# A change to a kernel

A Trainium2 kernel in raw Bass. Each change is traced through the code before it is run; then its result is given, and at the end why.

## The inputs

From the reference program:

~~~python
kernel_name = 'mk_xattn_seq_d1_seqx_r4_edb9d5'
~~~

The reference program's inputs, by name, type and shape:

~~~text
x: float32 [8, 256, 256]
ctx_1024: float32 [8, 256, 256]
mask_BxSxS2_fk0: float32 [8, 256, 256]
L0_xattn_Wq: float32 [256, 256]
L0_xattn_bq: float32 [256]
L0_xattn_Wk: float32 [256, 256]
L0_xattn_bk: float32 [256]
L0_xattn_Wv: float32 [256, 256]
L0_xattn_bv: float32 [256]
L0_xattn_Wo: float32 [256, 256]
L0_xattn_bo: float32 [256]
L0_xattn_Wg: float32 [256, 256]
L0_xattn_bg: float32 [256]
L0_xattn_W1: float32 [1024, 256]
L0_xattn_b1: float32 [1024]
L0_xattn_W2: float32 [256, 1024]
L0_xattn_b2: float32 [256]
L0_xattn_g1: float32 [256]
L0_xattn_be1: float32 [256]
L0_xattn_g2: float32 [256]
L0_xattn_be2: float32 [256]
~~~

## The kernel

This version passes the check below. Parts that the changes do not touch are left out, as marked.

~~~python
from contextlib import ExitStack
import concourse.bass as bass
from concourse import mybir
F32 = mybir.dt.float32
F16 = mybir.dt.float16
BF16 = mybir.dt.bfloat16
ALU = mybir.AluOpType
ACT = mybir.ActivationFunctionType
P = 128
BATCHES, S, D = 8, 256, 256
HEADS = 16
HD = D // HEADS
FF = 1024
NT = S // P
NK = D // P
NF = FF // P
UNITS = NF // 2
# ... lines 18 to 20 left out
SCALE = HD ** -0.5
GROUP = 4
GROUPS = HEADS // GROUP
COLS = P // GROUP
T_LAG = 2
SM_RING = 4
PT_RING = 8
PARTS = 2
STACK = 80
# ... lines 30 to 37 stand in the diff
SLOT_LN1, SLOT_XT = 1, 3
SLOT_Q, SLOT_K = 5, 8
SLOT_X_BIAS = 4
SLOT_ON, SLOT_PROJ_O = 4, 6
SLOT_MASK = 11
SLOT_L2T = 9
# ... lines 44 to 49 stand in the diff
    scratch = nc.dram_tensor("qk_scratch", [2, 2, PARTS, D, S], F16, kind="Internal").ap()
    with ExitStack() as stack:
        def sb(name, shape, dt=F32):
            return stack.enter_context(nc.sbuf_tensor(name, shape, dt))
        def bank(name):
            return stack.enter_context(nc.psum_tensor(name, [P, 512], F32))
        def sem(name):
            return stack.enter_context(nc.semaphore(name))
# ... lines 58 to 65 stand in the diff
        w1_lo = sb("w1_lo", [P, NK, FF], BF16)
        w2_hi = sb("w2_hi", [P, NF, D], F16)
        w2_lo = sb("w2_lo", [P, NF, D], BF16)
# ... lines 69 to 74 stand in the diff
        bv_wide = sb("bv_wide", [P, NK, P])
        minus_half = sb("minus_half", [P, NT])
        bog = sb("bog", [P, D])
        bias_t2 = sb("bias_t2", [P, D])
        x_in = [sb(f"x_in{p}", [P, NT, D]) for p in range(2)]
# ... lines 80 to 82 left out
        xn = sb("xn", [P, NT, D])
        xT = [sb(f"xT{q}", [P, NK, S], F16) for q in range(PARTS)]
        qk_parts = sb("qk_parts", [P, 2, PARTS, NK, S], F16)
        q_stack = [sb(f"q_stack{p}", [STACK, HEADS, S], F16) for p in range(2)]
        k_stack = [sb(f"k_stack{p}", [STACK, HEADS, S], F16) for p in range(2)]
        v_cols = [sb(f"v_cols{p}", [P, NT, HEADS, COLS]) for p in range(2)]
# ... lines 89 to 95 left out
        o_norm = sb("o_norm", [P, NT, HEADS, HD])
# ... lines 97 to 99 left out
        x_res = [sb(f"x_res{p}", [P, NT, D]) for p in range(2)]
        x_bias = sb("x_bias", [P, NT, D])
        t2 = sb("t2", [P, NT, D])
        t2_b2 = sb("t2_b2", [P, NT, D])
# ... lines 104 to 106 left out
        tn = sb("tn", [P, NT, D])
        tT = [sb(f"tT{q}", [P, NK, S], F16) for q in range(PARTS)]
        relu32 = sb("relu32", [P, 2, 2, S])
        hid = [sb(f"hid{q}", [P, NF, S], F16) for q in range(PARTS)]
        y = sb("y", [P, NT, D])
        score_bank = [bank(f"score_bank{n}") for n in range(2)]
        turn_bank = [bank(f"turn_bank{n}") for n in range(2)]
        av_bank = bank("av_bank")
        lin = [bank(f"lin{n}") for n in range(3)]
        def halves(t):
            return t[:, :].rearrange("p (h c) -> p h c", h=2)
# ... lines 118 to 125 stand in the diff
        res_loaded = [sem(f"res_loaded{p}") for p in range(2)]
        scratch_written = sem("scratch_written")
# ... lines 128 to 137 stand in the diff
        q_ready, q_hi, q_split = sem("q_ready"), sem("q_hi"), sem("q_split")
        k_ready, k_hi, k_split = sem("k_ready"), sem("k_hi"), sem("k_split")
        v_ready, v_copied = sem("v_ready"), sem("v_copied")
        mask_ready = sem("mask_ready")
        scores_ready, max_done, sub_done = sem("scores_ready"), sem("max_done"), sem("sub_done")
        turned, exp_done, av_ready, av_copied = sem("turned"), sem("exp_done"), sem("av_ready"), sem("av_copied")
        ot_ready, recip_done, o_done = sem("ot_ready"), sem("recip_done"), sem("o_done")
        on_ready, on_hi, on_split = sem("on_ready"), sem("on_hi"), sem("on_split")
        ctx_hi, ctx_split, x_bias_done = sem("ctx_hi"), sem("ctx_split"), sem("x_bias_done")
        proj_ready, t2_done, t2_b2_done = sem("proj_ready"), sem("t2_done"), sem("t2_b2_done")
        st2_done, mv2_done, var2_done = sem("st2_done"), sem("mv2_done"), sem("var2_done")
        rstd2_done, tn_done = sem("rstd2_done"), sem("tn_done")
        l2t_ready, l2t_hi, l2t_split = sem("l2t_ready"), sem("l2t_hi"), sem("l2t_split")
        f1_ready, f1_hi, f1_relu, f1_split = sem("f1_ready"), sem("f1_hi"), sem("f1_relu"), sem("f1_split")
        f2_ready, y_done = sem("f2_ready"), sem("y_done")
# ... lines 153 to 161 left out
            step(BATCHES // 2, 1, False, False, True)
        def batch(tensor, j, p, back):
            return tensor[j + (p - back) // 2, (p - back) % 2]
        def behind(i, h, lag, has_b, has_c):
            return (i - 1, h - lag, has_b) if h >= lag else (i - 2, HEADS + h - lag, has_c)
# ... lines 167 to 180 stand in the diff
                if has_a:
# ... lines 182 to 188 stand in the diff
                        sp.sem_inc(sp_passed, 1)
                    sp.dma_start(mask_in[p][:, :, :], batch(mask_t, j, p, 0)).then_inc(mask_loaded[p], 16)
# ... lines 191 to 213 stand in the diff
                                         ).then_inc(stacked[p], 16)
            run_steps(sp, step)
        @block.tensor
        def _(pe):
            def turn(dst, src):
                for k in range(2):
                    for t in range(2):
                        last = pe.transpose(dst[:, k, t * P:(t + 1) * P], src[:, t, k * P:(k + 1) * P],
                                            ident[:, :])
                return last
            def product(dst, left, right, start, stop, open_group=False):
                pairs = ((0, 0), (1, 0), (0, 1))
                for n, (a, b) in enumerate(pairs):
# ... lines 227 to 252 stand in the diff
                last.then_inc(late_mm, 1)
            def scores(b, h, p):
                if h == 0:
                    pe.wait_ge(stacked[p], nth_of_parity(b, p, 16 * 8))
                if not isinstance(b, int) or b * HEADS + h >= 2:
                    pe.wait_ge(max_done, b * HEADS * NT + (h - 1) * NT)
                for t in range(NT):
                    last = pe.matmul(halves(score_bank[h % 2])[:, t, :], q_stack[p][:, h, t * P:(t + 1) * P],
                                     k_stack[p][:, h, :], start=True, stop=True)
                last.then_inc(scores_ready, 1)
            def turn_scores(b, h):
                pe.wait_ge(sub_done, b * HEADS + h + 1)
                if not isinstance(b, int) or b * HEADS + h >= 2:
                    pe.wait_ge(exp_done, b * HEADS + h - 1)
                turn(halves(turn_bank[h % 2]), masked[:, h % SM_RING, :, :]).then_inc(turned, 1)
            def apply_v(b, g, p):
# ... lines 269 to 271 left out
                if not isinstance(b, int) or b * GROUPS + g >= 1:
                    pe.wait_ge(av_copied, b * GROUPS + g)
                for t in range(NT):
                    for j in range(GROUP):
                        h = g * GROUP + j
                        last = pe.matmul(av_bank[j * COLS:(j + 1) * COLS, 0:S], v_cols[p][:, t, h, :],
                                         probsT[:, h % PT_RING, t, :], start=t == 0, stop=t == NT - 1,
                                         skip_group_check=True)
                last.then_inc(av_ready, 1)
            def project(bank_, w):
                for m in range(NK):
                    for k in range(NK):
                        last = product(halves(bank_)[:, m, :],
                                       [t[:, w, k, m * P:(m + 1) * P] for t in (w_hi, w_lo)],
                                       [xT[0][:, k, :], xT[1][:, k, :]], k == 0, k == NK - 1)
                return last
            def step(j, p, has_a, has_b, has_c):
                i = 2 * j + p
# ... lines 290 to 297 stand in the diff
                    tb, th, present = behind(i, h, T_LAG, has_b, has_c)
                    if present:
                        turn_scores(tb, th)
                    if h % GROUP == T_LAG % GROUP:
                        tb, th, present = behind(i, h, T_LAG + GROUP, has_b, has_c)
# ... lines 303 to 309 stand in the diff
                                last = product(halves(v_bank)[:, t, :],
                                               [z[:, k, t * P:(t + 1) * P] for z in xT],
                                               [w_hi[:, WV, k, :], w_lo[:, WV, k, :]], k == 0, k == NK - 1)
                        last.then_inc(v_ready, 1)
                    if has_c and h in SLOT_OT:
                        u = SLOT_OT.index(h)
# ... lines 316 to 322 left out
                        dst = ot_bank[u][:, :].rearrange("p (t g c) -> p t g c", t=NT, g=2)
                        for g in range(2):
                            for t in range(NT):
                                last = pe.transpose(dst[:, t, g, :],
                                                    oT_wide[:, 2 * u + g, t * P:(t + 1) * P], ident[:, :])
                        last.then_inc(ot_ready, 1)
# ... lines 329 to 335 stand in the diff
                                    [w_hi[:, WG, k, :], w_lo[:, WG, k, :]], t == 0 and k == 0, False,
                                    open_group=True)
                    if has_a and h == SLOT_XT:
                        if isinstance(i, int) and i == 0:
                            pe.wait_ge(eye_in, 16)
                        pe.wait_ge(xn_done, (i + 1) * NT)
# ... lines 342 to 348 stand in the diff
                        turn(halves(on_bank), o_norm[:, :, :, :].rearrange("p t h d -> p t (h d)")
# ... lines 350 to 356 stand in the diff
                        pe.wait_ge(on_split, c + 1)
                        for t in range(NT):
                            for k in range(NK):
                                last = product(halves(proj_bank)[:, t, :], [z[:, k, t * P:(t + 1) * P] for z in oT],
                                               [w_hi[:, WO, k, :], w_lo[:, WO, k, :]], False, k == NK - 1,
# ... lines 362 to 376 stand in the diff
                        if u == 3:
                            pe.wait_ge(f1_relu, c * NF + 2)
                        for half in range(2):
                            m = 2 * u + half
                            for k in range(NK):
                                last = product(halves(f1_bank[u])[:, half, :],
                                               [w[:, k, m * P:(m + 1) * P] for w in (w1_hi, w1_lo)],
                                               [tT[0][:, k, :], tT[1][:, k, :]], k == 0, k == NK - 1)
                        last.then_inc(f1_ready, 1)
                    if has_c and h in SLOT_F2:
# ... lines 387 to 392 stand in the diff
                                    last = product(halves(f2_bank)[:, t, :], [z[:, k, t * P:(t + 1) * P] for z in hid],
                                                   [w2_hi[:, k, :], w2_lo[:, k, :]],
                                                   k == 0 and t == 0, k == NF - 1, open_group=True)
# ... lines 396 to 420 stand in the diff
                c = i - 2
                for h in range(HEADS):
                    tb, th, present = behind(i, h, T_LAG, has_b, has_c)
                    if present:
                        act.wait_ge(turned, tb * HEADS + th + 1)
                        if not isinstance(tb, int) or tb * HEADS + th >= PT_RING:
# ... lines 427 to 429 left out
                    if h % GROUP == T_LAG % GROUP:
                        tb, th, present = behind(i, h, T_LAG + GROUP, has_b, has_c)
                        if present:
                            g = th // GROUP
                            act.wait_ge(av_ready, tb * GROUPS + g + 1)
                            act.copy(oT_wide[:, g, :], av_bank[:, 0:S]).then_inc(av_copied, 1)
                    if has_c and h == SLOT_ON:
                        act.wait_ge(on_ready, c + 1)
                        act.copy(oT[0][:, :, :], halves(on_bank)).then_inc(on_hi, 1)
                    if has_a and h == SLOT_XT:
                        act.wait_ge(xt_ready, i + 1)
                        act.copy(xT[0][:, :, :], halves(xt_bank)).then_inc(xt_hi, 1)
                    for slot, kind, ready, bank_, hi in ((SLOT_Q, 0, q_ready, q_bank, q_hi),
                                                         (SLOT_K, 1, k_ready, k_bank, k_hi)):
# ... lines 444 to 452 stand in the diff
                                               ACT.Identity, bias=bias).then_inc(hi, 1)
                    if has_c and h == SLOT_L2T:
                        act.wait_ge(l2t_ready, c + 1)
                        act.copy(tT[0][:, :, :], halves(l2t_bank)).then_inc(l2t_hi, 1)
                    if has_c and h in SLOT_F1:
                        u = SLOT_F1.index(h)
# ... lines 459 to 461 left out
                        for half in range(2):
                            m = 2 * u + half
                            act.activation(relu32[:, u % 2, half, :], halves(f1_bank[u])[:, half, :], ACT.Relu,
                                           bias=bias_h[:, m:m + 1]).then_inc(f1_relu, 1)
                        act.wait_ge(f1_relu, c * NF + 2 * u + 2)
                        act.copy(hid[0][:, 2 * u:2 * u + 2, :], relu32[:, u % 2, :, :]).then_inc(f1_hi, 1)
                    if has_b and h == SLOT_CTX:
                        act.wait_ge(ctx_loaded[q], nth_of_parity(i - 1, q, 16))
                        act.copy(cT[0][:, :, :], ctx_in[q][:, :, :]).then_inc(ctx_hi, 1)
# ... lines 471 to 479 stand in the diff
                    act.wait_ge(late_done, 1)
                if has_c:
                    act.wait_ge(y_done, c + 1)
                    act.dma_start(batch(out_t, j, p, 2), y[:, :, :]).then_inc(y_free, 16)
            run_steps(act, step)
            act.wait_ge(y_free, (BATCHES + 1) * 16)
        @block.vector
        def _(dve):
            def moments(src, stats, mv, var, sems, b):
# ... lines 489 to 491 left out
                for t in range(NT):
                    dve.wait_ge(st_done, b * NT + t + 1)
                    dve.sem_inc(dve_passed, 1)
                    dve.bn_aggr(mv[:, t, :], stats[:, t, :]).then_inc(mv_done, 1)
                dve.wait_ge(mv_done, (b + 1) * NT)
                dve.tensor_scalar(var[:, :], mv[:, :, 1], EPS, None, ALU.add).then_inc(var_done, 1)
            def normalize(src, mv, rstd, dst, rstd_done, done, b):
                dve.wait_ge(rstd_done, b + 1)
# ... lines 500 to 536 stand in the diff
                dve.wait_ge(hi_sem, count)
                dve.tensor_tensor(dst, halves(bank_), hi, ALU.subtract).then_inc(split, 1)
            def step(j, p, has_a, has_b, has_c):
                i = 2 * j + p
                q = 1 - p
                c = i - 2
                for h in range(HEADS + 1):
                    s = h - 1
                    if has_c and s in SLOT_OT:
                        u = SLOT_OT.index(s)
                        wide = ot_bank[u][:, :].rearrange("p (t h c) -> p t h c", t=NT, c=COLS)
                        heads = slice(u * HEADS // 2, (u + 1) * HEADS // 2)
                        dve.wait_ge(ot_ready, c * 2 + u + 1)
                        dve.reciprocal(recip[:, :, heads], wide[:, :, :, HD]).then_inc(recip_done, 1)
                        dve.wait_ge(recip_done, c * 2 + u + 1)
                        dve.tensor_tensor(o_norm[:, :, heads, :], wide[:, :, :, 0:HD],
                                          recip[:, :, heads].unsqueeze(3).to_broadcast([P, NT, HEADS // 2, HD]),
                                          ALU.mult).then_inc(o_done, 1)
                    if has_c and s == SLOT_ON:
# ... lines 556 to 561 stand in the diff
                        dve.tensor_tensor(t2[:, :, :], halves(proj_bank), x_bias[:, :, :],
                                          ALU.add).then_inc(t2_done, 1)
                        dve.wait_ge(t2_done, c + 1)
                        moments(t2, stats2, mv2, var2, (st2_done, mv2_done, var2_done), c)
                    if has_c and s == SLOT_PROJ_O + 1:
                        normalize(t2, mv2, rstd2, tn, rstd2_done, tn_done, c)
# ... lines 568 to 573 stand in the diff
                                dve.scalar_tensor_tensor(qk_parts[:, kind, 1, m, :], halves(bank_)[:, m, :],
                                                         bias, qk_parts[:, kind, 0, m, :],
                                                         ALU.add, ALU.subtract).then_inc(split, 1)
                    if has_c and s == SLOT_L2T:
                        low_part(tT[1][:, :, :], l2t_bank, tT[0][:, :, :], l2t_hi, c + 1, l2t_split)
                    if has_c and s in SLOT_F1:
                        u = SLOT_F1.index(s)
                        dve.wait_ge(f1_hi, c * UNITS + u + 1)
                        dve.tensor_tensor(hid[1][:, 2 * u:2 * u + 2, :], relu32[:, u % 2, :, :],
                                          hid[0][:, 2 * u:2 * u + 2, :], ALU.subtract).then_inc(f1_split, 1)
                    if has_b and s == SLOT_CTX:
                        dve.wait_ge(ctx_hi, i)
                        dve.tensor_tensor(cT[1][:, :, :], ctx_in[q][:, :, :], cT[0][:, :, :],
                                          ALU.subtract).then_inc(ctx_split, 1)
                    if h < HEADS and has_b:
# ... lines 589 to 593 left out
                        if not isinstance(b, int) or b * HEADS + h >= SM_RING:
                            dve.wait_ge(turned, b * HEADS + h + 1 - SM_RING)
                        dve.sem_inc(dve_passed, 1)
                        for t in range(NT):
                            dve.tensor_tensor_reduce(masked[:, ring, t, :], halves(score_bank[h % 2])[:, t, :],
                                                     mask_bias[q][:, t, :], 1.0, LOWEST, ALU.add, ALU.max,
                                                     top[:, ring, t:t + 1]).then_inc(max_done, 1)
                    if has_a and h == SLOT_LN1 and not (isinstance(i, int) and i == 0):
                        dve.wait_ge(x_loaded[p], nth_of_parity(i, p, 16))
                        moments(x_in[p], stats1, mv1, var1, (st1_done, mv1_done, var1_done), i)
                    if has_a and h == SLOT_LN1 + 1 and not (isinstance(i, int) and i == 0):
                        dve.wait_ge(xt_ready, i)
                        normalize(x_in[p], mv1, rstd1, xn, rstd1_done, xn_done, i)
                    if has_a and h == SLOT_MASK:
                        dve.wait_ge(mask_loaded[p], nth_of_parity(i, p, 16))
                        dve.tensor_scalar(mask_bias[p][:, :, :], mask_in[p][:, :, :], 1.0, MASKED,
                                          ALU.subtract, ALU.mult).then_inc(mask_ready, 1)
                if has_c:
                    dve.wait_ge(f2_ready, c + 1)
# ... lines 613 to 620 stand in the diff
            pool.memset(minus_half[:, :], -0.5).then_inc(half_set, 1)
            def inverse_root(rstd, var, var_done, rstd_done, b):
# ... lines 623 to 644 stand in the diff
                i = 2 * j + p
                c = i - 2
                for h in range(HEADS):
                    sb_, sh, present = behind(i, h, 1, has_b, has_c)
                    if present:
                        ring = sh % SM_RING
                        pool.wait_ge(max_done, (sb_ * HEADS + sh + 1) * NT)
                        pool.tensor_tensor(masked[:, ring, :, :], masked[:, ring, :, :],
                                           top[:, ring, :].unsqueeze(2).to_broadcast([P, NT, S]),
# ... lines 654 to 660 stand in the diff
                        inverse_root(rstd1, var1, var1_done, rstd1_done, i)
                    if has_c and h == SLOT_PROJ_O + 1:
                        inverse_root(rstd2, var2, var2_done, rstd2_done, c)
                    if has_c and h == SLOT_T2_B2:
# ... lines 665 to 672 stand in the diff
    import concourse.bacc as bacc
    from concourse.bass_utils import run_bass_kernel_spmd
    a = {k.replace("L0_xattn_", ""): np.asarray(v) for k, v in inputs.items()}
    def columns(v):
        return v.reshape(-1, P).T
    arrays = {
# ... lines 679 to 682 left out
        "W1T": a["W1"].T, "W2T": a["W2"].T,
        "cols": np.concatenate([columns(a[n]) for n in ("g1", "be1", "bq", "bk", "bv", "g2", "be2", "b1")], axis=1),
        "rows": np.stack([a["bo"], a["bg"], a["b2"]]),
# ... lines 686 to 689 left out
    args = [nc.dram_tensor(k, v.shape, mybir.dt.from_np(v.dtype), kind="ExternalInput").ap()
            for k, v in arrays.items()]
    args.append(nc.dram_tensor("out", (BATCHES, S, D), F32, kind="ExternalOutput").ap())
# ... lines 693 to 695 left out
~~~

## The check

Each version is built for the chip and then run in the instruction-level simulator with its race detector on. The run must end, and the outputs must be finite and agree with the reference within bounds. A version can fail by a data race, a semaphore race, a deadlock, NaN or inf, wrong values, a read of memory that it has not written, or a refusal by the build. The simulator fills memory that was never written with NaN and refuses most reads of bytes that still belong to an earlier tile.

## Change 1, to the kernel above

~~~diff
--- before.py
+++ after.py
@@ -30,8 +30,11 @@
 Q_PARTS = (0, 0, 1, 1)
 K_PARTS = (0, 1, 0, 1)
 C_G1, C_BE1, C_B, C_G2, C_BE2, C_B1 = 0, 2, 4, 10, 12, 14
+H_COL = 8
 N_COLS = 22
-WQ, WK, WV, WO, WG = range(5)
+WQ, WK, WV, WO, WG, W1, W2 = range(7)
+PARTS_DONE = {WQ: NK, WK: 2 * NK, WV: 3 * NK, W1: 4 * NK, WO: 4 * NK + 1, WG: 4 * NK + 2, W2: 4 * NK + 4}
+W2_HALVES = [slice(n * NF // 2, (n + 1) * NF // 2) for n in range(2)]
 SLOT_V = 0
 SLOT_OT = (1, 3)
 SLOT_PROJ_CTX = (1, 2)
@@ -44,6 +47,7 @@
 SLOT_F1 = (10, 11, 12, 13)
 SLOT_F2 = {13: (0,), 14: (1,), 15: (2, 3)}
 SLOT_T2_B2 = 12
+SLOT_OG_PARTS, SLOT_W2_PARTS = 9, (11, 13)
 SLOT_CTX = 13
 def build(nc, x, ctxT, mask, wqT, wkT, wvT, woT, wgT, w1T, w2T, cols, rows, eye, out):
     x_t, mask_t, ctx_t, out_t = (v.rearrange("(j e) (t p) d -> j e p t d", e=2, p=P) for v in (x, mask, ctxT, out))
@@ -58,8 +62,6 @@
         w_raw = sb("w_raw", [P, 5, NK, D])
         w1_raw = sb("w1_raw", [P, NK, FF])
         w2_raw = sb("w2_raw", [P, NF, D])
-        w_scaled = sb("w_scaled", [P, 3, NK, D])
-        w1_scaled = sb("w1_scaled", [P, NK, FF])
         w_hi = sb("w_hi", [P, 5, NK, D], F16)
         w_lo = sb("w_lo", [P, 5, NK, D], BF16)
         w1_hi = sb("w1_hi", [P, NK, FF], F16)
@@ -69,6 +71,7 @@
         col = sb("col", [P, N_COLS])
         row = sb("row", [P, 3, D])
         ident = sb("ident", [P, P])
+        gain_q = sb("gain_q", [P, NK])
         bias_qkv = sb("bias_qkv", [P, 6])
         bias_q = sb("bias_q", [P, 2])
         bias_h = sb("bias_h", [P, NF])
@@ -118,8 +121,10 @@
         v_bank, ot_bank, proj_bank, xt_bank = lin[2], [lin[0], lin[2]], lin[1], lin[0]
         q_bank, on_bank, k_bank, l2t_bank = lin[0], lin[2], lin[0], lin[2]
         f1_bank, f2_bank = [lin[1], lin[0], lin[2], lin[1]], lin[0]
+        first_k_bank = lin[1]
         cols_in, eye_in, rows_in = sem("cols_in"), sem("eye_in"), sem("rows_in")
-        qkv_in, og_in, w1_in, w2_in = sem("qkv_in"), sem("og_in"), sem("w1_in"), sem("w2_in")
+        qkv_in = [sem(f"{n}_in") for n in ("wq", "wk", "wv")]
+        og_in, w1_in, w2_in = sem("og_in"), sem("w1_in"), sem("w2_in")
         x_loaded = [sem(f"x_loaded{p}") for p in range(2)]
         mask_loaded = [sem(f"mask_loaded{p}") for p in range(2)]
         ctx_loaded = [sem(f"ctx_loaded{p}") for p in range(2)]
@@ -128,10 +133,9 @@
         stacked = [sem(f"stacked{p}") for p in range(2)]
         y_free = sem("y_free")
         dve_passed, sp_passed = sem("dve_passed"), sem("sp_passed")
-        w_scaled_done, w_hi_done, w_lo_done = sem("w_scaled_done"), sem("w_hi_done"), sem("w_lo_done")
-        wx_hi_done, wx_lo_done, w1_scaled_done = sem("wx_hi_done"), sem("wx_lo_done"), sem("w1_scaled_done")
+        gain_done, w_hi_done, w_lo_done = sem("gain_done"), sem("w_hi_done"), sem("w_lo_done")
         bias_mm, bias_done, late_mm, late_done = sem("bias_mm"), sem("bias_done"), sem("late_mm"), sem("late_done")
-        zeroed, half_set = sem("zeroed"), sem("half_set")
+        v_zeroed, q_zeroed, k_zeroed, half_set = sem("v_zeroed"), sem("q_zeroed"), sem("k_zeroed"), sem("half_set")
         st1_done, mv1_done, var1_done = sem("st1_done"), sem("mv1_done"), sem("var1_done")
         rstd1_done, xn_done = sem("rstd1_done"), sem("xn_done")
         xt_ready, xt_hi, xt_split = sem("xt_ready"), sem("xt_hi"), sem("xt_split")
@@ -167,14 +171,21 @@
         block = stack.enter_context(nc.Block())
         @block.sync
         def _(sp):
+            def load_weight(n, w, loaded):
+                sp.dma_start(w_raw[:, n, :, :], w.rearrange("(k p) n -> p k n", p=P)).then_inc(loaded, 16)
+            sp.dma_start(x_in[0][:, :, :], x_t[0, 0]).then_inc(x_loaded[0], 16)
             sp.dma_start(col[:, :], cols).then_inc(cols_in, 16)
-            sp.dma_start(x_in[0][:, :, :], x_t[0, 0]).then_inc(x_loaded[0], 16)
-            for n, w in ((WQ, wqT), (WK, wkT), (WV, wvT)):
-                sp.dma_start(w_raw[:, n, :, :], w.rearrange("(k p) n -> p k n", p=P)).then_inc(qkv_in, 16)
+            load_weight(WQ, wqT, qkv_in[WQ])
             sp.dma_start(ident[:, :], eye).then_inc(eye_in, 16)
-            for n, w in ((WO, woT), (WG, wgT)):
-                sp.dma_start(w_raw[:, n, :, :], w.rearrange("(k p) n -> p k n", p=P)).then_inc(og_in, 16)
-            sp.dma_start(row[:, :, :], rows.partition_broadcast(P)).then_inc(rows_in, 16)
+            load_weight(WK, wkT, qkv_in[WK])
+            load_weight(WV, wvT, qkv_in[WV])
+            sp.dma_start(w1_raw[:, :, :], w1T.rearrange("(k p) n -> p k n", p=P)).then_inc(w1_in, 16)
+            sp.dma_start(x_in[1][:, :, :], x_t[0, 1]).then_inc(x_loaded[1], 16)
+            def late_loads():
+                load_weight(WO, woT, og_in)
+                load_weight(WG, wgT, og_in)
+                sp.dma_start(row[:, :, :], rows.partition_broadcast(P)).then_inc(rows_in, 16)
+                sp.dma_start(w2_raw[:, :, :], w2T.rearrange("(k p) n -> p k n", p=P)).then_inc(w2_in, 16)
             def step(j, p, has_a, has_b, has_c):
                 i = 2 * j + p
                 q = 1 - p
@@ -182,7 +193,6 @@
                     if not isinstance(i, int) or i >= 2:
                         sp.wait_ge(xn_done, (i - 1) * NT)
                         sp.sem_inc(sp_passed, 1)
-                    if not isinstance(i, int) or i >= 1:
                         sp.dma_start(x_in[p][:, :, :], batch(x_t, j, p, 0)).then_inc(x_loaded[p], 16)
                     if not isinstance(i, int) or i >= 2:
                         sp.wait_ge(mask_ready, i - 1)
@@ -191,23 +201,21 @@
                 if has_b:
                     sp.dma_start(ctx_in[q][:, :, :], batch(ctx_t, j, p, 1)).then_inc(ctx_loaded[q], 16)
                     sp.dma_start(x_res[q][:, :, :], batch(x_t, j, p, 1)).then_inc(res_loaded[q], 16)
+                if isinstance(i, int) and i == 1:
+                    late_loads()
                 if has_a:
                     if not isinstance(i, int) or i >= 2:
                         sp.wait_ge(stacked[p], nth_of_parity(i - 2, p, 16 * 8))
                         sp.sem_inc(sp_passed, 1)
                         sp.wait_ge(scores_ready, (i - 1) * HEADS)
                         sp.sem_inc(sp_passed, 1)
-                    sp.wait_ge(q_split, (i + 1) * NK)
-                    sp.sem_inc(sp_passed, 1)
-                    sp.dma_start(scratch[p, 0].rearrange("t (k p) s -> p t k s", p=P),
-                                 qk_parts[:, 0, :, :, :]).then_inc(scratch_written, 16)
-                    sp.wait_ge(k_split, (i + 1) * NK)
-                    sp.sem_inc(sp_passed, 1)
-                    sp.dma_start(scratch[p, 1].rearrange("t (k p) s -> p t k s", p=P),
-                                 qk_parts[:, 1, :, :, :]).then_inc(scratch_written, 16)
-                    sp.wait_ge(scratch_written, (i + 1) * 32)
-                    sp.sem_inc(sp_passed, 1)
-                    for kind, dst, parts in ((0, q_stack[p], Q_PARTS), (1, k_stack[p], K_PARTS)):
+                    for kind, split, dst, parts in ((0, q_split, q_stack[p], Q_PARTS), (1, k_split, k_stack[p], K_PARTS)):
+                        sp.wait_ge(split, (i + 1) * NK)
+                        sp.sem_inc(sp_passed, 1)
+                        sp.dma_start(scratch[p, kind].rearrange("t (k p) s -> p t k s", p=P),
+                                     qk_parts[:, kind, :, :, :]).then_inc(scratch_written, 16)
+                        sp.wait_ge(scratch_written, i * 32 + (kind + 1) * 16)
+                        sp.sem_inc(sp_passed, 1)
                         for n, part in enumerate(parts):
                             sp.dma_start(dst[n * HD:(n + 1) * HD, :, :],
                                          scratch[p, kind, part].rearrange("(h r) s -> r h s", r=HD)
@@ -227,26 +235,22 @@
                     last = pe.matmul(dst, left[a], right[b], start=start and n == 0,
                                      stop=stop and n == len(pairs) - 1, skip_group_check=open_group)
                 return last
-            def bias_qkv_products():
-                pe.wait_ge(cols_in, 16)
-                pe.wait_ge(qkv_in, 48)
-                for w in range(3):
-                    for m in range(NK):
-                        for k in range(NK):
-                            last = pe.matmul(lin[1][:, 2 * w + m:2 * w + m + 1],
-                                             w_raw[:, w, k, m * P:(m + 1) * P],
-                                             col[:, C_BE1 + k:C_BE1 + k + 1], start=k == 0, stop=k == NK - 1)
-                last.then_inc(bias_mm, 1)
-            def late_bias_products():
+            def shift_products(w, column, features, shift):
+                for m in range(features // P):
+                    for k in range(NK):
+                        last = pe.matmul(lin[2][:, column + m:column + m + 1], w[:, k, m * P:(m + 1) * P],
+                                         col[:, shift + k:shift + k + 1], start=k == 0, stop=k == NK - 1)
+                return last
+            def project_shift(w):
+                pe.wait_ge(qkv_in[w], 16)
+                return shift_products(w_raw[:, w, :, :], w * NK, D, C_BE1)
+            def late_shifts():
+                project_shift(WV)
                 pe.wait_ge(w1_in, 16)
-                pe.wait_ge(k_split, NK)
-                for m in range(NF):
-                    for k in range(NK):
-                        last = pe.matmul(lin[0][:, m:m + 1], w1_raw[:, k, m * P:(m + 1) * P],
-                                         col[:, C_BE2 + k:C_BE2 + k + 1], start=k == 0, stop=k == NK - 1)
-                last.then_inc(late_mm, 1)
+                shift_products(w1_raw, H_COL, FF, C_BE2).then_inc(late_mm, 1)
+            def output_of_v_bias():
                 pe.wait_ge(og_in, 32)
-                pe.wait_ge(bias_done, 3)
+                pe.wait_ge(late_done, 3)
                 for k in range(NK):
                     last = pe.matmul(lin[1][:, 0:D], bv_wide[:, k, :], w_raw[:, WO, k, :],
                                      start=k == 0, stop=k == NK - 1)
@@ -290,8 +294,8 @@
                 q = 1 - p
                 c = i - 2
                 if isinstance(i, int) and i == 1:
-                    pe.wait_ge(late_done, 3)
-                    pe.wait_ge(zeroed, 8)
+                    pe.wait_ge(q_zeroed, 1)
+                    pe.wait_ge(k_zeroed, 3)
                 for h in range(HEADS):
                     if has_b:
                         scores(i - 1, h, q)
@@ -303,7 +307,10 @@
                         if present:
                             apply_v(tb, th // GROUP, q if h >= T_LAG + GROUP else p)
                     if has_b and h == SLOT_V:
-                        if not isinstance(i, int) or i >= 2:
+                        if isinstance(i, int) and i == 1:
+                            pe.wait_ge(w_lo_done, PARTS_DONE[WV])
+                            pe.wait_ge(late_done, 2)
+                        else:
                             pe.wait_ge(v_copied, i - 1)
                         for t in range(NT):
                             for k in range(NK):
@@ -329,7 +336,8 @@
                     if has_c and h in SLOT_PROJ_CTX:
                         t = SLOT_PROJ_CTX.index(h)
                         if t == 0:
-                            pe.wait_ge(wx_lo_done, 2)
+                            pe.wait_ge(w_lo_done, PARTS_DONE[WG])
+                            pe.wait_ge(late_done, 5)
                             pe.wait_ge(ctx_split, c + 1)
                         for k in range(NK):
                             product(halves(proj_bank)[:, t, :], [z[:, k, t * P:(t + 1) * P] for z in cT],
@@ -342,7 +350,7 @@
                         if has_c:
                             pe.wait_ge(o_done, c * 2 + 1)
                         elif i >= 1:
-                            pe.wait_ge(k_split, i * NK)
+                            pe.wait_ge(q_split, i * NK)
                         turn(halves(xt_bank), xn[:, :, :]).then_inc(xt_ready, 1)
                     if has_c and h == SLOT_ON:
                         pe.wait_ge(o_done, (c + 1) * 2)
@@ -350,7 +358,9 @@
                              ).then_inc(on_ready, 1)
                     if has_a and h == SLOT_Q:
                         if isinstance(i, int) and i == 0:
-                            pe.wait_ge(w_lo_done, 3)
+                            pe.wait_ge(cols_in, 16)
+                            project_shift(WQ).then_inc(bias_mm, 1)
+                            pe.wait_ge(w_lo_done, PARTS_DONE[WQ])
                         pe.wait_ge(xt_split, i + 1)
                         project(q_bank, WQ).then_inc(q_ready, 1)
                     if has_c and h == SLOT_PROJ_O:
@@ -362,15 +372,18 @@
                                                open_group=True)
                         last.then_inc(proj_ready, 1)
                     if has_a and h == SLOT_K:
-                        pe.wait_ge(q_split, (i + 1) * NK)
-                        project(k_bank, WK).then_inc(k_ready, 1)
+                        if isinstance(i, int) and i == 0:
+                            project_shift(WK).then_inc(bias_mm, 1)
+                            pe.wait_ge(w_lo_done, PARTS_DONE[WK])
+                        else:
+                            pe.wait_ge(q_split, (i + 1) * NK)
+                        project(first_k_bank if isinstance(i, int) and i == 0 else k_bank, WK).then_inc(k_ready, 1)
                     if has_c and h == SLOT_L2T:
                         pe.wait_ge(tn_done, (c + 1) * NT)
                         turn(halves(l2t_bank), tn[:, :, :]).then_inc(l2t_ready, 1)
                     if has_c and h in SLOT_F1:
                         u = SLOT_F1.index(h)
                         if u == 0:
-                            pe.wait_ge(wx_lo_done, 4)
                             pe.wait_ge(l2t_split, c + 1)
                         if u == 1 and has_a:
                             pe.wait_ge(k_split, (i + 1) * NK)
@@ -387,6 +400,8 @@
                         for u in SLOT_F2[h]:
                             pe.wait_ge(f1_split, c * UNITS + u + 1)
                             if u == 0:
+                                pe.wait_ge(w_lo_done, PARTS_DONE[W2])
+                            if u == 0:
                                 pe.wait_ge(f1_relu, c * NF + 4)
                             for t in range(NT):
                                 for k in (2 * u, 2 * u + 1):
@@ -396,25 +411,35 @@
                             if u == UNITS - 1:
                                 last.then_inc(f2_ready, 1)
                 if isinstance(i, int) and i == 0:
-                    late_bias_products()
-            bias_qkv_products()
+                    late_shifts()
+                if isinstance(i, int) and i == 1:
+                    output_of_v_bias()
             run_steps(pe, step)
         @block.scalar
         def _(act):
             act.sem_inc(y_free, 16)
-            act.dma_start(w1_raw[:, :, :], w1T.rearrange("(k p) n -> p k n", p=P)).then_inc(w1_in, 16)
-            act.dma_start(w2_raw[:, :, :], w2T.rearrange("(k p) n -> p k n", p=P)).then_inc(w2_in, 16)
-            for w in range(3):
-                act.wait_ge(w_scaled_done, (w + 1) * NK)
-                act.copy(w_hi[:, w, :, :], w_scaled[:, w, :, :]).then_inc(w_hi_done, 1)
+            def scaled_high(hi, raw, gain):
+                for k in range(NK):
+                    act.activation(hi[:, k, :], raw[:, k, :], ACT.Copy, scale=gain[:, k:k + 1]).then_inc(w_hi_done, 1)
+            act.wait_ge(cols_in, 16)
+            act.wait_ge(gain_done, 1)
+            for w in (WQ, WK):
+                act.wait_ge(qkv_in[w], 16)
+                scaled_high(w_hi[:, w, :, :], w_raw[:, w, :, :], gain_q if w == WQ else col[:, C_G1:C_G1 + NK])
             def late_weights():
-                act.wait_ge(og_in, 32)
-                for w in (WO, WG):
-                    act.copy(w_hi[:, w, :, :], w_raw[:, w, :, :]).then_inc(wx_hi_done, 1)
-                act.wait_ge(w1_scaled_done, NK)
-                act.copy(w1_hi[:, :, :], w1_scaled[:, :, :]).then_inc(wx_hi_done, 1)
-                act.wait_ge(w2_in, 16)
-                act.copy(w2_hi[:, :, :], w2_raw[:, :, :]).then_inc(wx_hi_done, 1)
+                act.wait_ge(qkv_in[WV], 16)
+                scaled_high(w_hi[:, WV, :, :], w_raw[:, WV, :, :], col[:, C_G1:C_G1 + NK])
+                act.wait_ge(w1_in, 16)
+                scaled_high(w1_hi, w1_raw, col[:, C_G2:C_G2 + NK])
+            def later_weights(h):
+                if h == SLOT_OG_PARTS:
+                    act.wait_ge(og_in, 32)
+                    for w in (WO, WG):
+                        act.copy(w_hi[:, w, :, :], w_raw[:, w, :, :]).then_inc(w_hi_done, 1)
+                if h in SLOT_W2_PARTS:
+                    tiles = W2_HALVES[SLOT_W2_PARTS.index(h)]
+                    act.wait_ge(w2_in, 16)
+                    act.copy(w2_hi[:, tiles, :], w2_raw[:, tiles, :]).then_inc(w_hi_done, 1)
             def step(j, p, has_a, has_b, has_c):
                 i = 2 * j + p
                 q = 1 - p
@@ -444,9 +469,11 @@
                         if has_a and h == slot:
                             act.wait_ge(ready, i + 1)
                             if isinstance(i, int) and i == 0:
-                                act.wait_ge(bias_done, 2)
+                                act.wait_ge(bias_done, (2, 3)[kind])
                             if not isinstance(i, int) or i >= 1:
                                 act.wait_ge(scratch_written, i * 32)
+                            if isinstance(i, int) and i == 0 and kind == 1:
+                                bank_ = first_k_bank
                             for m in range(NK):
                                 bias = (bias_q[:, m:m + 1], bias_qkv[:, NK + m:NK + m + 1])[kind]
                                 act.activation(qk_parts[:, kind, 0, m, :], halves(bank_)[:, m, :],
@@ -471,9 +498,11 @@
                     if has_b and h == SLOT_V:
                         act.wait_ge(v_ready, i)
                         if isinstance(i, int) and i == 1:
-                            act.wait_ge(zeroed, 4)
+                            act.wait_ge(v_zeroed, 4)
                         act.copy(v_cols[q][:, :, :, 0:HD],
                                  halves(v_bank).rearrange("p t (h d) -> p t h d", d=HD)).then_inc(v_copied, 1)
+                    if isinstance(i, int) and i == 1:
+                        later_weights(h)
                 if isinstance(i, int) and i == 0:
                     late_weights()
                 if isinstance(i, int) and i == 1:
@@ -500,37 +529,57 @@
                 for t in range(NT):
                     dve.tensor_scalar(dst[:, t, :], src[:, t, :], mv[:, t, 0:1], rstd[:, t:t + 1],
                                       ALU.subtract, ALU.mult).then_inc(done, 1)
-            dve.wait_ge(cols_in, 16)
-            dve.wait_ge(qkv_in, 48)
-            for w in range(3):
-                for k in range(NK):
-                    gain = col[:, C_G1 + k:C_G1 + k + 1]
-                    dve.tensor_scalar(w_scaled[:, w, k, :], w_raw[:, w, k, :], gain,
-                                      SCALE if w == WQ else 1.0, ALU.mult, ALU.mult).then_inc(w_scaled_done, 1)
+            dve.memset(q_stack[0][len(Q_PARTS) * HD:STACK, :, :], 0.0).then_inc(q_zeroed, 1)
             dve.wait_ge(x_loaded[0], 16)
             moments(x_in[0], stats1, mv1, var1, (st1_done, mv1_done, var1_done), 0)
+            dve.wait_ge(cols_in, 16)
+            dve.tensor_scalar(gain_q[:, :], col[:, C_G1:C_G1 + NK], SCALE, None, ALU.mult).then_inc(gain_done, 1)
             normalize(x_in[0], mv1, rstd1, xn, rstd1_done, xn_done, 0)
-            for w in range(3):
-                dve.wait_ge(w_hi_done, w + 1)
-                dve.tensor_tensor(w_lo[:, w, :, :], w_scaled[:, w, :, :], w_hi[:, w, :, :],
-                                  ALU.subtract).then_inc(w_lo_done, 1)
-            dve.wait_ge(bias_mm, 1)
-            dve.tensor_tensor(bias_qkv[:, :], lin[1][:, 0:6], col[:, C_B:C_B + 6], ALU.add).then_inc(bias_done, 1)
-            dve.wait_ge(bias_done, 1)
-            dve.tensor_scalar(bias_q[:, :], bias_qkv[:, 0:2], SCALE, None, ALU.mult).then_inc(bias_done, 1)
-            dve.tensor_copy(bv_wide[:, :, :], bias_qkv[:, 4:6].unsqueeze(2).to_broadcast([P, NK, P])
-                            ).then_inc(bias_done, 1)
+            def scaled_low(w, lo, raw, hi, gain):
+                for k in range(NK):
+                    dve.wait_ge(w_hi_done, PARTS_DONE[w] - NK + k + 1)
+                    dve.scalar_tensor_tensor(lo[:, k, :], raw[:, k, :], gain[:, k:k + 1], hi[:, k, :],
+                                             ALU.mult, ALU.subtract).then_inc(w_lo_done, 1)
+            def project_low(w):
+                scaled_low(w, w_lo[:, w, :, :], w_raw[:, w, :, :], w_hi[:, w, :, :],
+                           gain_q if w == WQ else col[:, C_G1:C_G1 + NK])
+            def shift_bias(kind):
+                dve.wait_ge(bias_mm, kind + 1)
+                here = slice(kind * NK, (kind + 1) * NK)
+                dve.tensor_tensor(bias_qkv[:, here], lin[2][:, here], col[:, C_B + kind * NK:C_B + (kind + 1) * NK],
+                                  ALU.add).then_inc(bias_done, 1)
+                if kind == 0:
+                    dve.wait_ge(bias_done, 1)
+                    dve.tensor_scalar(bias_q[:, :], bias_qkv[:, here], SCALE, None, ALU.mult).then_inc(bias_done, 1)
+            dve.wait_ge(gain_done, 1)
+            project_low(WQ)
             def late_setup():
-                dve.wait_ge(w1_in, 16)
-                for k in range(NK):
-                    dve.tensor_scalar(w1_scaled[:, k, :], w1_raw[:, k, :], col[:, C_G2 + k:C_G2 + k + 1],
-                                      None, ALU.mult).then_inc(w1_scaled_done, 1)
+                project_low(WV)
                 dve.wait_ge(late_mm, 1)
-                dve.tensor_tensor(bias_h[:, :], lin[0][:, 0:NF], col[:, C_B1:C_B1 + NF],
+                dve.tensor_tensor(bias_h[:, :], lin[2][:, H_COL:H_COL + NF], col[:, C_B1:C_B1 + NF],
                                   ALU.add).then_inc(late_done, 1)
+                dve.tensor_tensor(bias_qkv[:, 2 * NK:3 * NK], lin[2][:, 2 * NK:3 * NK],
+                                  col[:, C_B + 2 * NK:C_B + 3 * NK], ALU.add).then_inc(late_done, 1)
+                dve.wait_ge(late_done, 2)
+                dve.tensor_copy(bv_wide[:, :, :], bias_qkv[:, 2 * NK:3 * NK].unsqueeze(2).to_broadcast([P, NK, P])
+                                ).then_inc(late_done, 1)
+                scaled_low(W1, w1_lo, w1_raw, w1_hi, col[:, C_G2:C_G2 + NK])
+            def later_low_parts(s):
+                if s == SLOT_OG_PARTS:
+                    for w in (WO, WG):
+                        dve.wait_ge(w_hi_done, PARTS_DONE[w])
+                        dve.tensor_tensor(w_lo[:, w, :, :], w_raw[:, w, :, :], w_hi[:, w, :, :],
+                                          ALU.subtract).then_inc(w_lo_done, 1)
+                if s in SLOT_W2_PARTS:
+                    n = SLOT_W2_PARTS.index(s)
+                    tiles = W2_HALVES[n]
+                    dve.wait_ge(w_hi_done, PARTS_DONE[W2] - 1 + n)
+                    dve.tensor_tensor(w2_lo[:, tiles, :], w2_raw[:, tiles, :], w2_hi[:, tiles, :],
+                                      ALU.subtract).then_inc(w_lo_done, 1)
+            def residual_bias():
                 dve.wait_ge(rows_in, 16)
                 dve.tensor_tensor(bog[:, :], row[:, 0, :], row[:, 1, :], ALU.add).then_inc(late_done, 1)
-                dve.wait_ge(late_done, 2)
+                dve.wait_ge(late_done, 4)
                 dve.wait_ge(late_mm, 2)
                 dve.tensor_tensor(bias_t2[:, :], lin[1][:, 0:D], bog[:, :], ALU.add).then_inc(late_done, 1)
             def low_part(dst, bank_, hi, hi_sem, count, split):
@@ -556,6 +605,9 @@
                         low_part(oT[1][:, :, :], on_bank, oT[0][:, :, :], on_hi, c + 1, on_split)
                     if has_a and s == SLOT_XT:
                         low_part(xT[1][:, :, :], xt_bank, xT[0][:, :, :], xt_hi, i + 1, xt_split)
+                        if isinstance(i, int) and i == 0:
+                            project_low(WK)
+                            shift_bias(0)
                     if has_c and s == SLOT_PROJ_O:
                         dve.wait_ge(proj_ready, c + 1)
                         dve.wait_ge(x_bias_done, c + 1)
@@ -568,6 +620,9 @@
                     for slot, kind, bank_, hi, split in ((SLOT_Q, 0, q_bank, q_hi, q_split),
                                                          (SLOT_K, 1, k_bank, k_hi, k_split)):
                         if has_a and s == slot:
+                            if isinstance(i, int) and i == 0 and kind == 1:
+                                shift_bias(1)
+                                bank_ = first_k_bank
                             dve.wait_ge(hi, (i + 1) * NK)
                             for m in range(NK):
                                 bias = (bias_q[:, m:m + 1], bias_qkv[:, NK + m:NK + m + 1])[kind]
@@ -613,8 +668,12 @@
                     dve.wait_ge(t2_b2_done, c + 1)
                     dve.wait_ge(y_free, (c + 1) * 16)
                     dve.tensor_tensor(y[:, :, :], halves(f2_bank), t2_b2[:, :, :], ALU.add).then_inc(y_done, 1)
+                    if isinstance(i, int) and i == 1:
+                        later_low_parts(s)
                 if isinstance(i, int) and i == 0:
                     late_setup()
+                if isinstance(i, int) and i == 1:
+                    residual_bias()
             run_steps(dve, step)
         @block.gpsimd
         def _(pool):
@@ -623,22 +682,18 @@
                 pool.wait_ge(var_done, b + 1)
                 pool.tensor_tensor(rstd[:, :], var[:, :], minus_half[:, :], ALU.pow).then_inc(rstd_done, 1)
             pool.wait_ge(half_set, 1)
+            def zero_rows(t):
+                pool.memset(t[len(Q_PARTS) * HD:STACK, :, :], 0.0).then_inc(k_zeroed, 1)
+            zero_rows(k_stack[0])
+            pool.wait_ge(k_zeroed, 1)
             inverse_root(rstd1, var1, var1_done, rstd1_done, 0)
             for p in range(2):
-                pool.memset(v_cols[p][:, :, :, HD:HD + 1], 1.0).then_inc(zeroed, 1)
-                pool.memset(v_cols[p][:, :, :, HD + 1:COLS], 0.0).then_inc(zeroed, 1)
-            pool.wait_ge(zeroed, 4)
-            for p in range(2):
-                for t in (q_stack[p], k_stack[p]):
-                    pool.memset(t[len(Q_PARTS) * HD:STACK, :, :], 0.0).then_inc(zeroed, 1)
-            pool.wait_ge(zeroed, 8)
-            def late_weights():
-                for n, (lo, full, hi) in enumerate(
-                        [(w_lo[:, w, :, :], w_raw[:, w, :, :], w_hi[:, w, :, :]) for w in (WO, WG)]
-                        + [(w1_lo[:, :, :], w1_scaled[:, :, :], w1_hi[:, :, :]),
-                           (w2_lo[:, :, :], w2_raw[:, :, :], w2_hi[:, :, :])]):
-                    pool.wait_ge(wx_hi_done, n + 1)
-                    pool.tensor_tensor(lo, full, hi, ALU.subtract).then_inc(wx_lo_done, 1)
+                pool.memset(v_cols[p][:, :, :, HD:HD + 1], 1.0).then_inc(v_zeroed, 1)
+                pool.memset(v_cols[p][:, :, :, HD + 1:COLS], 0.0).then_inc(v_zeroed, 1)
+            pool.wait_ge(v_zeroed, 4)
+            zero_rows(q_stack[1])
+            zero_rows(k_stack[1])
+            pool.wait_ge(k_zeroed, 3)
             def rows_over_tiles(r):
                 return r.unsqueeze(1).to_broadcast([P, NT, D])
             def step(j, p, has_a, has_b, has_c):
@@ -654,7 +709,7 @@
                                            ALU.subtract).then_inc(sub_done, 1)
                     if has_c and h == SLOT_X_BIAS:
                         pool.wait_ge(res_loaded[p], nth_of_parity(c, p, 16))
-                        pool.wait_ge(late_done, 3)
+                        pool.wait_ge(late_done, 5)
                         pool.tensor_tensor(x_bias[:, :, :], x_res[p][:, :, :], rows_over_tiles(bias_t2[:, :]),
                                            ALU.add).then_inc(x_bias_done, 1)
                     if has_a and h == SLOT_LN1 and not (isinstance(i, int) and i == 0):
@@ -665,8 +720,6 @@
                         pool.wait_ge(t2_done, c + 1)
                         pool.tensor_tensor(t2_b2[:, :, :], t2[:, :, :], rows_over_tiles(row[:, 2, :]),
                                            ALU.add).then_inc(t2_b2_done, 1)
-                if isinstance(i, int) and i == 0:
-                    late_weights()
             run_steps(pool, step)
 def kernel(**inputs):
     import numpy as np
~~~

### Trace

1. The diff in order.
 - Constants: `H_COL`, `W1`, `W2`, `PARTS_DONE`, `W2_HALVES`, `SLOT_OG_PARTS` and `SLOT_W2_PARTS` are new.
 - Buffers: `w_scaled` and `w1_scaled` go, `gain_q` comes, and `first_k_bank = lin[1]`.
 - Semaphores: `qkv_in` becomes three; `gain_done`, `v_zeroed`, `q_zeroed` and `k_zeroed` come.
 - Sync: loads are reordered, `x_in[1]` loads early, `late_loads` runs at i=1, and the scratch round trip is split per kind.
 - Tensor: shift products go into `lin[2]`, with new waits on `w_lo_done`, `late_done` and the zeroing.
 - Scalar: `scaled_high`, `late_weights`, `later_weights(h)`.
 - Vector: `scaled_low`, `shift_bias`, `late_setup`, `later_low_parts(s)`, `residual_bias`.
 - Pool: memsets are split and its low-part work is removed.

2. Counts in `PARTS_DONE`, with NK = 2: WQ 2, WK 4, WV 6, W1 8, WO 9, WG 10, W2 12. ACT increments `w_hi_done` twice each for WQ, WK, WV and W1 (8), then WO and WG (10), then two W2 halves (12). This matches. `scaled_low` for W1 waits for 8-2+0+1 = 7 and then 8, as ACT produces them.

3. Sync. Is `x_in[1]` loaded twice? The load now sits inside the `i >= 2` guard, so i=1 uses only the early one, giving `x_loaded[1]` = 16. Scratch at i=0: the waits are 16 and then 32, and each DMA is waited before the next is issued, so no other increment can fill the count. At i=1 they are 48 and 64. ACT's `scratch_written >= i*32` still covers both kinds. This closes.

4. Zeroing. Rows 64 to 79 of `q_stack[0]` are cleared by DVE (`q_zeroed` 1). Pool clears `k_stack[0]`, `q_stack[1]` and `k_stack[1]` (`k_zeroed` 3). PE waits for both before i=1 scores. The stack DMAs write rows 0 to 63 only. V padding has four increments and ACT waits for `v_zeroed` 4. All writers are present.

5. Gains. `gain_q` is written by DVE after `cols_in`; ACT waits `cols_in` and `gain_done` 1, and DVE itself waits `gain_done`. The scale `gain[:, k:k+1]` is a per-partition [128,1] operand, which the Trainium skill's ScalarE page allows. The DVE form takes two SBUF tensors and a pointer scalar, all starting at partition 0, so no quadrant mismatch arises.

6. First step, does it hang? DVE does moments, gain, normalize and `project_low(WQ)` (`w_lo_done` 2). PE transposes at h=3, ACT gives `xt_hi`, and DVE gives `xt_split`, then `project_low(WK)` (4) and `shift_bias(0)`: `bias_done` 1, 2. PE at h=5 needs `w_lo_done` 2 and issues the WQ shift, `bias_mm` 1. At h=8 the WK shift gives `bias_mm` 2, `shift_bias(1)` gives `bias_done` 3, and ACT's K waits for 3. Then `late_setup` makes `w_lo_done` 6, `late_done` 3 and `w_lo_done` 8. No cycle here.

7. Can PE and DVE meet in `lin[2]`? `shift_bias(0)` reads columns 0:2 after `bias_mm` 1. PE's `project_shift(WK)` writes columns 2:4 of the same bank after only `qkv_in[WK]`, `w_lo_done` 2 and `xt_split` 1. Nothing makes PE wait for `bias_done` 1. The same holds for `shift_bias(1)` against `project_shift(WV)`. The bytes are disjoint, but the Trainium skill's PSUM page says TensorE and VectorE on one bank and quadrant at once raise a collision, whatever the columns. In time, DVE does the two WK low parts, each 256 elements, before the read, while PE performs twelve matmuls of 256 columns for Q. An overlap is therefore possible, not certain. This stays open as a candidate.

8. Bank reuse later. V at i=1 overwrites `lin[2]` after `late_done` 2, by which the reads of `bias_h` and the V bias are finished. `first_k_bank` is read by ACT and DVE before DVE reaches `late_done` 3, which `output_of_v_bias` awaits before it writes `lin[1]`. Transposing into `lin[0]` at i=1 waits `q_split` for 2, which suffices because K went to `lin[1]`. The `late_done` order is 1, 2, 3, then 4 for `bog` and 5 for `bias_t2`; Pool and PE wait for 5. These close.

9. Low parts of WO, WG and W2. ACT calls `later_weights(h)` inside its `for h` loop at i=1, so slots 9, 11 and 13 are met. Where is DVE's counterpart? The printed lines are:
 `dve.tensor_tensor(y[:, :, :], halves(f2_bank), ...)` followed at the same indent by `if isinstance(i, int) and i == 1:` and `later_low_parts(s)`.
 That indent is the body of `if has_c:`, which itself stands after the `for h in range(HEADS + 1)` loop.

10. Does the call ever happen with effect? At i=1, c = -1, a batch that does not exist, so `has_c` should be false. The `run_steps` lines for the first trips are left out, but the answer does not depend on them. After the loop h = 16 and s = 15, and 15 is neither 9 nor in (11, 13). Even if the call ran, it would issue nothing. For i=0 or i>=2 the condition `i == 1` is false. So `w_lo` for WO and WG, and all of `w2_lo`, are never written.

11. Could another engine supply the count? Pool's old `late_weights` and its `wx_lo_done` are removed. The printed increments of `w_lo_done` are in `scaled_low` (8 in total) and in `later_low_parts` (none issued). The final value is 8.

12. Who waits for more? PE at i=2, h=1, in the context projection: `pe.wait_ge(w_lo_done, PARTS_DONE[WG])`, which is 10. It stands ahead of any read of `w_lo[:, WG]`, so the unwritten bytes are not read; PE stops there. The i=1 waits, 6 for WV and `late_done` 2, are met. DVE finishes i=1 and `residual_bias`, then in i=2 runs out of scores from PE. ACT and Pool follow. Every schedule ends with PE at 8 < 10.

13. Weighing. The stop at `w_lo_done` 10 is certain on every schedule, because the call sits outside the slot loop. The `lin[2]` bank overlap comes earlier in program order but touches disjoint columns and depends on timing or on how strictly bank sharing is judged, so it ranks second. No wrong value or unwritten read is reached, since the wait guards them. The forecast is a hang in the third step.

Verdict before the run: it deadlocks (chance of passing: 2 in 100).

### Result

The version failed with a data race.

~~~text
PsumBankConflict: PSUM bank conflict (core 0): PE WRITE(lin2) and the earlier DVE READ(lin2) both use PSUM bank 7, partitions 0-31, and nothing orders them: the earlier instruction is DVE instruction #15 and engine PE is only synchronized with DVE instructions through #12.
Prior Instruction I-2626 : DVE TensorTensor wait:S[bias_mm]>=1 out=[dt.float32@bias_qkv_set:[[6, 128], [1, 2]]] in=[dt.float32@lin2_set:[[512, 128], [1, 2]], dt.float32@col_set+4:[[22, 128], [1, 2]]] op=AluOpType.add  update:S[bias_done]++1
Current Instruction I-256 :  PE Matmult wait:S[wk_in]>=16 out=[dt.float32@lin2_set+2:[[512, 128], [1, 1]]] in=[dt.float32@col_set+2:[[22, 128], [1, 1]], dt.float32@w_raw_set+512:[[2560, 128], [1, 128]]] start_tensor_calc=True stop_tensor_calc=False tile_size=(128, 128) tile_position=(0, 0) 
~~~

## Trying a fix

Step 7 found it: the WK shift's write (I-256) meets `shift_bias(0)`'s read (I-2626, DVE #15) in bank 7; PE knows DVE through #12. PE needs `bias_done` 1 there and 3 before `project_shift(WV)`. Steps 9 to 12's unissued `later_low_parts(s)` needs the slot loop.

~~~diff
--- before.py
+++ after.py
@@ -246,4 +246,5 @@
                 return shift_products(w_raw[:, w, :, :], w * NK, D, C_BE1)
             def late_shifts():
+                pe.wait_ge(bias_done, 3)
                 project_shift(WV)
                 pe.wait_ge(w1_in, 16)
@@ -374,4 +375,5 @@
                     if has_a and h == SLOT_K:
                         if isinstance(i, int) and i == 0:
+                            pe.wait_ge(bias_done, 1)
                             project_shift(WK).then_inc(bias_mm, 1)
                             pe.wait_ge(w_lo_done, PARTS_DONE[WK])
@@ -664,4 +666,6 @@
                         dve.tensor_scalar(mask_bias[p][:, :, :], mask_in[p][:, :, :], 1.0, MASKED,
                                           ALU.subtract, ALU.mult).then_inc(mask_ready, 1)
+                    if isinstance(i, int) and i == 1:
+                        later_low_parts(s)
                 if has_c:
                     dve.wait_ge(f2_ready, c + 1)
@@ -669,6 +673,4 @@
                     dve.wait_ge(y_free, (c + 1) * 16)
                     dve.tensor_tensor(y[:, :, :], halves(f2_bank), t2_b2[:, :, :], ALU.add).then_inc(y_done, 1)
-                    if isinstance(i, int) and i == 1:
-                        later_low_parts(s)
                 if isinstance(i, int) and i == 0:
                     late_setup()
~~~

Each shift product now starts after the DVE read before it in `lin[2]`. DVE reaches `bias_done` 1 from `bias_mm` 1 and 3 from `bias_mm` 2, both issued earlier by PE, so no cycle forms. In the slot loop DVE waits for `w_hi_done` 9 to 12, which ACT issues at slots 9, 11 and 13, and `w_lo_done` reaches 12. The risk left is a second fault near a left-out line. Chance of passing: 85 in 100.

The patched version passed the check.

The run confirms that the patched version is free of the reported conflict and ends; it was not run on a chip. The patch cures the fault, but no run tested any hunk alone. It gives up the overlap of PE's WK shift with DVE's work up to `bias_done` 1, that of the K projection, which waited for `w_lo_done` 4 already, with the read in `shift_bias(0)`, and that of the WV and W1 shifts with DVE's work up to `bias_done` 3. Another place to mend is the destination, which was not run: the WQ and WK shifts could each go to a bank of its own that is idle at i=0, such as `av_bank` and `turn_bank[0]`, with DVE's reads moved along. Moving only one of them would leave the WV shift unordered against the DVE read of the round still in `lin[2]`.

## Why change 1 failed

The rule that decides the case is in the Trainium skill's PSUM page and in the message: ordering goes by bank and quadrant, so disjoint columns do not help. The kernel before the change issued all six bias columns into `lin[1]` ahead of the single `bias_mm` increment, and PE's next write there waited for `bias_done` 3. By the PSUM page, a real overlap on a chip raises `PSUM_COLLISION` and can corrupt the read.

The trace in hindsight. Step 7 found both unordered pairs, but called the overlap "possible, not certain". Step 13 then ranked it below the hang because it "depends on timing or on how strictly bank sharing is judged". That was assumed. The check runs a race detector, and the message says that "nothing orders them": it reports missing order, not measured overlap. Step 7's own list of PE's waits showed that order to be missing on every schedule, in step i=0. The hang lies at i=2, so the conflict is met first.

Steps 9 to 12 hold from the printed code, but that hang was not run, since the conflict stopped the version earlier. The patched version does not have it: the call now stands inside the loop, where s reaches 9, 11 and 13.

To carry over. When a change splits one batch of PSUM writes with a single reader into write-and-read rounds in the same bank and quadrant, check that each later PE write is ordered after the previous round's read, even at disjoint columns. Rank an unordered same-bank pair by where it stands in the program, not by estimated timing.
